# Group statistics moved from the Vector engine to GpSimd, with the Vector, Scalar and Tensor step order rearranged around them

A Trainium2 kernel in raw Bass, reviewed for correctness before it was run.

## The reference

~~~python
import numpy as np
import jax
import jax.numpy as jnp
def _softmax(x, axis=-1):
    return jax.nn.softmax(x, axis=axis)
def _gelu(x):
    return jax.nn.gelu(x, approximate=True)
def _silu(x):
    return jax.nn.silu(x)
def _sigmoid(x):
    return jax.nn.sigmoid(x)
def _layernorm(x, axis=-1, eps=1e-05):
    m = jnp.mean(x, axis=axis, keepdims=True)
    v = jnp.var(x, axis=axis, keepdims=True)
    return (x - m) / jnp.sqrt(v + eps)
def _scatter_add(tgt, idx, src, axis=0):
    return tgt.at[idx].add(src)
def _segment_sum(src, seg, n):
    return jax.ops.segment_sum(src, seg, n)
kernel_name = 'mk_conv_preact_d1_conv_nchw256_r4_735293'
def setup_inputs(seed: int=0):
    np.random.seed(seed)
    _w = jnp.asarray
    def _rec_inputs():
        import jax
        import jax.numpy as jnp
        _gk = jax.random.key(seed)
        x = -0.0002091 + 1 * jax.random.normal(jax.random.fold_in(_gk, 1), (32, 64, 56, 56), jnp.float32)
        return x
    x = _rec_inputs()
    def _L0_conv_setup():
        import jax, jax.numpy as jnp
        import numpy as np
        B, CIN, COUT, H, W, K, KH, KW = (32, 64, 64, 56, 56, 4, 3, 3)
        STRIDE, PAD = ((1, 1), [(1, 1), (1, 1)])
        key = jax.random.key(seed)
        ks = jax.random.split(key, 8)
        s_w = 1.0 / np.sqrt(CIN * KH * KW)
        return {'x': jax.random.normal(ks[0], (B, CIN, H, W), jnp.float32), 'weight': jax.random.normal(ks[1], (K, COUT, CIN, KH, KW), jnp.float32) * s_w, 'bias': jax.random.normal(ks[2], (K, COUT), jnp.float32) * s_w, 'fc1_w': jax.random.normal(ks[3], (K, CIN), jnp.float32) / np.sqrt(CIN), 'fc1_b': jax.random.normal(ks[4], (K,), jnp.float32) * 0.01, 'fc2_w': jax.random.normal(ks[5], (K, K), jnp.float32) / np.sqrt(K), 'fc2_b': jax.random.normal(ks[6], (K,), jnp.float32) * 0.01}
    _L0_conv_all = _L0_conv_setup()
    _L0_conv_in = {k: v for k, v in _L0_conv_all.items() if k in ('weight', 'bias', 'fc1_w', 'fc1_b', 'fc2_w', 'fc2_b')}
    del _L0_conv_all
    return {'x': x, 'L0_conv_weight': _L0_conv_in['weight'], 'L0_conv_bias': _L0_conv_in['bias'], 'L0_conv_fc1_w': _L0_conv_in['fc1_w'], 'L0_conv_fc1_b': _L0_conv_in['fc1_b'], 'L0_conv_fc2_w': _L0_conv_in['fc2_w'], 'L0_conv_fc2_b': _L0_conv_in['fc2_b']}
def reference(x, L0_conv_weight, L0_conv_bias, L0_conv_fc1_w, L0_conv_fc1_b, L0_conv_fc2_w, L0_conv_fc2_b):
    import jax
    import jax.numpy as jnp
    def _L0_conv_ref(x, weight, bias, fc1_w, fc1_b, fc2_w, fc2_b):
        import jax, jax.numpy as jnp
        import numpy as np
        B, CIN, COUT, H, W, K, KH, KW = (32, 64, 64, 56, 56, 4, 3, 3)
        STRIDE, PAD = ((1, 1), [(1, 1), (1, 1)])
        pooled = x.mean(axis=(2, 3))
        a = jax.nn.relu(jnp.einsum('bc,kc->bk', pooled, fc1_w) + fc1_b)
        att = jax.nn.softmax(jnp.einsum('bk,jk->bj', a, fc2_w) + fc2_b, axis=1)
        agg_w = jnp.einsum('bk,koihw->boihw', att, weight)
        agg_b = att @ bias
        def conv_one(xi, wi):
            return jax.lax.conv_general_dilated(xi[None], wi, window_strides=STRIDE, padding=PAD, dimension_numbers=('NCHW', 'OIHW', 'NCHW'))[0]
        out = jax.vmap(conv_one)(x, agg_w)
        return out + agg_b[:, :, None, None]
    def _gn(v, G=32, eps=1e-05):
        B_, C_, H_, W_ = v.shape
        g = v.reshape(B_, G, C_ // G, H_, W_)
        m = jnp.mean(g, axis=(2, 3, 4), keepdims=True)
        s = jnp.var(g, axis=(2, 3, 4), keepdims=True)
        return ((g - m) / jnp.sqrt(s + eps)).reshape(v.shape)
    def _ln_c(v, eps=1e-06):
        m = jnp.mean(v, axis=1, keepdims=True)
        s = jnp.var(v, axis=1, keepdims=True)
        return (v - m) / jnp.sqrt(s + eps)
    def _ln_t(v, eps=1e-05):
        m = jnp.mean(v, axis=-1, keepdims=True)
        s = jnp.var(v, axis=-1, keepdims=True)
        return (v - m) / jnp.sqrt(s + eps)
    def _to_tokens(v):
        B_, C_, H_, W_ = v.shape
        return v.reshape(B_, C_, H_ * W_).transpose(0, 2, 1)
    def _from_tokens(t, like):
        B_, C_, H_, W_ = like.shape
        return t.transpose(0, 2, 1).reshape(B_, C_, H_, W_)
    x = x + _L0_conv_ref(_gn(x), L0_conv_weight, L0_conv_bias, L0_conv_fc1_w, L0_conv_fc1_b, L0_conv_fc2_w, L0_conv_fc2_b)
    return x
_drawn_inputs = setup_inputs
def setup_inputs(seed=0):
    import zlib
    import numpy as np
    out = dict(_drawn_inputs(seed))
    spreads = {}
    factors = {'L0_conv_bias': 3.014,
     'L0_conv_fc1_w': 8.0,
     'L0_conv_fc1_b': 8.0,
     'L0_conv_fc2_w': 8.0,
     'L0_conv_fc2_b': 8.0}
    for name, (base, spread) in spreads.items():
        noise = np.random.default_rng([zlib.crc32(name.encode()), seed]).standard_normal(out[name].shape)
        drawn = base * np.exp(spread * noise) if base else spread * noise
        out[name] = jnp.asarray(drawn.astype(out[name].dtype))
    for name, factor in factors.items():
        out[name] = (out[name] * factor).astype(out[name].dtype)
    return out
~~~

## The kernel before

This version passed the check below.

~~~python
import concourse.bass as bass
from concourse import mybir
from concourse.alu_op_type import AluOpType as ALU
from contextlib import ExitStack
B, C, H, W, K, TAPS = 32, 64, 56, 56, 4, 9
PAIRS = B // 2
P = 2 * C
PIX = H * W
PW = W + 2
PAD = (H + 2) * PW
ROWS = 8
GROUPS = H // ROWS
GN = ROWS * W
TOP = 4 * GN
TAP_ORDER = (0, 1, 2, 6, 8, 3, 4, 5, 7)
CENTRE = TAP_ORDER.index(4)
LO_TAPS = 5
XSCALE = 512.0
WLIMIT = 32000.0
EPS = 1e-5
FC1, BIAS, B1, FC2, B2 = 0, K, 2 * K, 3 * K, 3 * K + K * K
SMALL = B2 + K
W_SEM = 16 * 8
H_SEM = 16 * 4
L_SEM = 16 * 2
O_SEM = 16 * 2
def dynamic_conv(nc, x, w_t, small, out):
    fp32, fp16 = mybir.dt.float32, mybir.dt.float16
    ACT, AX = mybir.ActivationFunctionType, mybir.AxisListType
    x_d = x.rearrange("(p i) c h w -> p (i c) (h w)", i=2)
    out_d = out.rearrange("(p i) c h w -> p (i c) (h w)", i=2)
    ctx = ExitStack()
    with ctx:
        def sb(name, shape, dt=fp32):
            return ctx.enter_context(nc.sbuf_tensor(name, shape, dt))
        def sem(name):
            return ctx.enter_context(nc.semaphore(name))
        x_sb = [sb(f"x{i}", [P, PIX]) for i in range(2)]
        o_sb = [sb(f"o{i}", [P, PIX]) for i in range(2)]
        xh = sb("xh", [P, PAD], fp16)
        xl = sb("xl", [P, PAD], fp16)
        LOW, BELOW, RIGHT = range(3)
        mov = [[sb(f"mov{i}{m}", [P, 3, PAD], fp16) for m in range(2)] for i in range(2)]
        w_sb = sb("w_sb", [P, K, TAPS * C])
        mix = sb("mix", [P, TAPS * C])
        wh = sb("wh", [P, TAPS * C], fp16)
        wl = sb("wl", [P, TAPS * C], fp16)
        st_hi = [[sb(f"st_hi{i}{m}", [P, TAPS * C], fp16) for m in range(2)] for i in range(2)]
        st_lo = [[sb(f"st_lo{i}{m}", [P, LO_TAPS * C], fp16) for m in range(2)] for i in range(2)]
        small_sb = sb("small_sb", [P, SMALL])
        group = sb("group", [P, P])
        image = sb("image", [P, P])
        ones = sb("ones", [P, P])
        eye = sb("eye", [P, C])
        neg_half = sb("neg_half", [P, 1])
        wpart = sb("wpart", [P, 1])
        wmax = sb("wmax", [P, 1])
        stats = sb("stats", [P, GROUPS, 6])
        mv = sb("mv", [P, 2])
        gm = sb("gm", [P, 2])
        dev = sb("dev", [P, 1])
        gvar = sb("gvar", [P, 1])
        var = sb("var", [P, 1])
        root = sb("root", [P, 1])
        newton = sb("newton", [P, 2])
        rstd = sb("rstd", [P, 1])
        sums = sb("sums", [P, K + 1])
        hid = sb("hid", [P, K])
        prod = sb("prod", [P, K, K])
        logit = sb("logit", [P, K])
        logit_b = sb("logit_b", [P, K])
        nmax = sb("nmax", [P, 1])
        ex = sb("ex", [P, K])
        exsum = sb("exsum", [P, 1])
        rsum = sb("rsum", [P, 1])
        bprod = sb("bprod", [P, K])
        bsum = sb("bsum", [P, 1])
        wrange = sb("wrange", [P, 1])
        wrecip = sb("wrecip", [P, 1])
        att = [sb(f"att{i}", [P, K]) for i in range(2)]
        std = [sb(f"std{i}", [P, 1]) for i in range(2)]
        xsc = [sb(f"xsc{i}", [P, 1]) for i in range(2)]
        xof = [sb(f"xof{i}", [P, 1]) for i in range(2)]
        wsc = [sb(f"wsc{i}", [P, 1]) for i in range(2)]
        par = [sb(f"par{i}", [P, 2]) for i in range(2)]
        out_par = [sb(f"out_par{i}", [P, 2]) for i in range(2)]
        acc = [ctx.enter_context(nc.psum_tensor(f"acc{t}", [P, 512], fp32)) for t in range(GROUPS)]
        tiny = ctx.enter_context(nc.psum_tensor("tiny", [P, 512], fp32))
        s_const = sem("s_const")
        s_sel = sem("s_sel")
        s_zero = sem("s_zero")
        s_wpart = sem("s_wpart")
        s_wmax = sem("s_wmax")
        x_top = [sem(f"x_top{i}") for i in range(2)]
        x_bot = [sem(f"x_bot{i}") for i in range(2)]
        dch = sem("dch")
        s_mv = sem("s_mv")
        s_gm = sem("s_gm")
        s_var = sem("s_var")
        s_root = sem("s_root")
        s_norm = sem("s_norm")
        s_sums = sem("s_sums")
        s_fc1 = sem("s_fc1")
        s_logit = sem("s_logit")
        s_exp = sem("s_exp")
        s_par = sem("s_par")
        s_part = sem("s_part")
        s_mix = sem("s_mix")
        s_wh = sem("s_wh")
        s_wl = sem("s_wl")
        s_xn = sem("s_xn")
        s_xh = sem("s_xh")
        s_xl = sem("s_xl")
        s_same = sem("s_same")
        w_in = [sem(f"w_in{i}") for i in range(2)]
        h_in = [sem(f"h_in{i}") for i in range(2)]
        l_in = [sem(f"l_in{i}") for i in range(2)]
        s_conv = sem("s_conv")
        s_outp = sem("s_outp")
        s_res = sem("s_res")
        stored = [sem(f"stored{i}") for i in range(2)]
        def plane(t):
            return t.rearrange("p (r c) -> p r c", c=PW)
        def inner(t, half):
            r0 = half * H // 2
            return plane(t)[:, 1 + r0:1 + r0 + H // 2, 1:1 + W]
        def rows_of(t, half):
            return t.rearrange("p (r c) -> p r c", c=W)[:, half * H // 2:(half + 1) * H // 2, :]
        halves = (slice(0, C), slice(C, P))
        block = ctx.enter_context(nc.Block())
        @block.sync
        def _(sp):
            def load(p, i):
                sp.dma_start(x_sb[i][:, 0:TOP], x_d[p, :, 0:TOP]).then_inc(x_top[i], 16)
                sp.dma_start(x_sb[i][:, TOP:PIX], x_d[p, :, TOP:PIX]).then_inc(x_bot[i], 16)
            def spread_weights(p, i):
                sp.wait_ge(s_wh, p + 1)
                for m in range(2):
                    for half in halves:
                        sp.dma_start(st_hi[i][m][half, :], wh[halves[m], :]).then_inc(w_in[i], 16)
                sp.wait_ge(s_wl, p + 1)
                for m in range(2):
                    own, other = halves[m], halves[1 - m]
                    sp.dma_start(st_lo[i][m][own, :], wl[own, 0:LO_TAPS * C]).then_inc(w_in[i], 16)
                    sp.dma_start(st_lo[i][m][other, 0:(LO_TAPS - 1) * C],
                                 wl[own, LO_TAPS * C:TAPS * C]).then_inc(w_in[i], 16)
            def spread_high(p, i, free):
                sp.wait_ge(s_xh, 2 * (p + 1))
                if free:
                    sp.wait_ge(s_conv, GROUPS * (p - 1))
                for kind, shift in ((BELOW, PW), (RIGHT, 1)):
                    for m in range(2):
                        own, other = halves[m], halves[1 - m]
                        sp.dma_start(mov[i][m][other, kind, 0:PAD - shift],
                                     xh[own, shift:PAD]).then_inc(h_in[i], 16)
            def spread_low(p, i):
                sp.wait_ge(s_xl, 2 * (p + 1))
                for m in range(2):
                    own, other = halves[m], halves[1 - m]
                    sp.dma_start(mov[i][m][other, LOW, :], xl[own, :]).then_inc(l_in[i], 16)
            def store_top(p, i):
                sp.wait_ge(s_res, GROUPS * p + TOP // GN)
                sp.dma_start(out_d[p, :, 0:TOP], o_sb[i][:, 0:TOP]).then_inc(stored[i], 16)
            def store_bottom(p, i):
                sp.wait_ge(s_res, GROUPS * (p + 1))
                sp.dma_start(out_d[p, :, TOP:PIX], o_sb[i][:, TOP:PIX]).then_inc(stored[i], 16)
            def step(p, i, more, free=True):
                spread_high(p, i, free)
                spread_low(p, i)
                if more:
                    load(p + 2, i)
                spread_weights(p, i)
                store_top(p - 1, 1 - i)
                store_bottom(p - 1, 1 - i)
            sp.dma_start(x_sb[0][:, 0:TOP], x_d[0, :, 0:TOP]).then_inc(x_top[0], 16)
            sp.dma_start(x_sb[0][:, TOP:PIX], x_d[0, :, TOP:PIX]).then_inc(x_bot[0], 16)
            sp.dma_start(small_sb[:], small).then_inc(s_const, 16)
            for half in halves:
                sp.dma_start(w_sb[half, :, :], w_t).then_inc(s_const, 16)
            load(1, 1)
            spread_high(0, 0, free=False)
            spread_low(0, 0)
            load(2, 0)
            spread_weights(0, 0)
            step(1, 1, True, free=False)
            with sp.Fori(1, PAIRS // 2 - 1) as q:
                step(2 * q, 0, True)
                step(2 * q + 1, 1, True)
            step(PAIRS - 2, 0, False)
            step(PAIRS - 1, 1, False)
            store_top(PAIRS - 1, 1)
            store_bottom(PAIRS - 1, 1)
            for i in range(2):
                sp.wait_ge(stored[i], O_SEM * PAIRS // 2)
        @block.gpsimd
        def _(pool):
            nc.gpsimd.memset(group[:], 0.5)
            nc.gpsimd.memset(image[:], 1.0)
            nc.gpsimd.memset(ones[:], 1.0)
            nc.gpsimd.memset(eye[:], 0.0)
            nc.gpsimd.memset(neg_half[:], -0.5).then_inc(s_sel, 1)
            pool.wait_ge(s_sel, 1)
            pairs_of = group[:].rearrange("k (g j) -> k g j", j=2)
            nc.gpsimd.affine_select(out=pairs_of, in_=pairs_of, compare_op=ALU.is_ge, fill=0.0, base=0,
                                    pattern=[[-2, P // 2], [0, 2]], channel_multiplier=1).then_inc(s_sel, 1)
            pool.wait_ge(s_sel, 2)
            nc.gpsimd.affine_select(out=pairs_of, in_=pairs_of, compare_op=ALU.is_ge, fill=0.0, base=1,
                                    pattern=[[2, P // 2], [0, 2]], channel_multiplier=-1).then_inc(s_sel, 1)
            low = image[:, 0:C]
            nc.gpsimd.affine_select(out=low, in_=low, compare_op=ALU.is_ge, fill=0.0, base=C - 1,
                                    pattern=[[0, C]], channel_multiplier=-1)
            high = image[:, C:P]
            nc.gpsimd.affine_select(out=high, in_=high, compare_op=ALU.is_ge, fill=0.0, base=-C,
                                    pattern=[[0, C]], channel_multiplier=1)
            nc.gpsimd.affine_select(out=eye[:], in_=eye[:], compare_op=ALU.not_equal, fill=1.0, base=0,
                                    pattern=[[-1, C]], channel_multiplier=1).then_inc(s_sel, 1)
            pool.wait_ge(s_sel, 4)
            nc.gpsimd.affine_select(out=eye[:], in_=eye[:], compare_op=ALU.not_equal, fill=1.0, base=-C,
                                    pattern=[[-1, C]], channel_multiplier=1).then_inc(s_sel, 1)
            pool.wait_ge(s_wpart, 1)
            nc.gpsimd.partition_all_reduce(wmax[:], wpart[:], P, bass.bass_isa.ReduceOp.max).then_inc(s_wmax, 1)
            with pool.Fori(0, PAIRS) as p:
                pool.wait_ge(s_var, p + 1)
                nc.gpsimd.tensor_tensor(root[:], var[:], neg_half[:], ALU.pow).then_inc(s_root, 1)
        @block.vector
        def _(dve):
            LINKS = 17
            def link(n, ins):
                ins.then_inc(dch, 1)
                dve.wait_ge(dch, n)
            def channel_stats(p, i, nth):
                n = LINKS * p
                for t in range(GROUPS):
                    if t == 0:
                        dve.wait_ge(x_top[i], 16 * nth)
                    if t == TOP // GN:
                        dve.wait_ge(x_bot[i], 16 * nth)
                    last = nc.vector.bn_stats(stats[:, t, :], x_sb[i][:, t * GN:(t + 1) * GN])
                link(n + 1, last)
            def channel_moments():
                nc.vector.bn_aggr(mv[:], stats[:]).then_inc(s_mv, 1)
            def group_stats(p, i):
                n = LINKS * p
                dve.wait_ge(s_gm, p + 1)
                link(n + 2, nc.vector.tensor_copy(gm[:], tiny[:, 0:2]))
                link(n + 3, nc.vector.tensor_tensor(dev[:], mv[:, 0:1], gm[:, 0:1], ALU.subtract))
                link(n + 4, nc.vector.scalar_tensor_tensor(out=gvar[:], in0=dev[:], scalar=dev[:], in1=gm[:, 1:2],
                                                           op0=ALU.mult, op1=ALU.add))
                nc.vector.tensor_scalar(var[:], gvar[:], EPS, None, ALU.add).then_inc(s_var, 1)
                dve.wait_ge(s_root, p + 1)
                link(n + 5, nc.vector.scalar_tensor_tensor(out=newton[:, 0:1], in0=root[:], scalar=root[:],
                                                           in1=var[:], op0=ALU.mult, op1=ALU.mult))
                link(n + 6, nc.vector.tensor_scalar(newton[:, 1:2], newton[:, 0:1], -0.5, 1.5, ALU.mult, ALU.add))
                link(n + 7, nc.vector.tensor_tensor(rstd[:], root[:], newton[:, 1:2], ALU.mult))
                nc.vector.tensor_scalar(std[i][:], var[:], rstd[:], None, ALU.mult)
                nc.vector.tensor_scalar(sums[:, K:K + 1], var[:], rstd[:], None, ALU.mult)
                nc.vector.tensor_scalar(sums[:, 0:K], small_sb[:, FC1:FC1 + K], dev[:], rstd[:],
                                        ALU.mult, ALU.mult).then_inc(s_sums, 1)
                nc.vector.tensor_scalar(xsc[i][:], rstd[:], XSCALE, None, ALU.mult)
                nc.vector.tensor_scalar(xof[i][:], gm[:, 0:1], rstd[:], -XSCALE,
                                        ALU.mult, ALU.mult).then_inc(s_norm, 1)
            def logits(p, i):
                n = LINKS * p
                dve.wait_ge(s_fc1, p + 1)
                nc.vector.tensor_scalar(wrange[:], tiny[:, 2 + K:3 + K], wmax[:], None, ALU.add)
                link(n + 8, nc.vector.tensor_tensor(hid[:], tiny[:, 2:2 + K], small_sb[:, B1:B1 + K], ALU.add))
                fc2 = small_sb[:, FC2:FC2 + K * K].rearrange("p (j k) -> p j k", k=K)
                link(n + 9, nc.vector.scalar_tensor_tensor(
                    out=prod[:], in0=hid[:].unsqueeze(1).to_broadcast([P, K, K]), scalar=0.0, in1=fc2,
                    op0=ALU.max, op1=ALU.mult))
                link(n + 10, nc.vector.tensor_reduce(logit[:], prod[:], AX.X, ALU.add))
                link(n + 11, nc.vector.tensor_tensor(logit_b[:], logit[:], small_sb[:, B2:B2 + K], ALU.add))
                nc.vector.tensor_reduce(nmax[:], logit_b[:], AX.X, ALU.max, negate=True).then_inc(s_logit, 1)
                link(n + 12, nc.vector.reciprocal(wrecip[:], wrange[:]))
                nc.vector.tensor_scalar(wsc[i][:], wrecip[:], WLIMIT, None, ALU.mult)
                nc.vector.tensor_scalar(par[i][:, 0:1], wrange[:], 1.0 / (WLIMIT * XSCALE), None, ALU.mult)
            def softmax(p, i):
                n = LINKS * p
                dve.wait_ge(s_exp, p + 1)
                link(n + 13, nc.vector.tensor_reduce(exsum[:], ex[:], AX.X, ALU.add))
                link(n + 14, nc.vector.reciprocal(rsum[:], exsum[:]))
                link(n + 15, nc.vector.tensor_scalar(att[i][:], ex[:], rsum[:], None, ALU.mult))
                link(n + 16, nc.vector.tensor_tensor(bprod[:], att[i][:], small_sb[:, BIAS:BIAS + K], ALU.mult))
                link(n + 17, nc.vector.tensor_reduce(bsum[:], bprod[:], AX.X, ALU.add))
                nc.vector.tensor_tensor(par[i][:, 1:2], bsum[:], gm[:, 0:1], ALU.add).then_inc(s_par, 1)
            def mixture(p, i):
                dve.wait_ge(s_par, p + 1)
                for k in range(K):
                    share = dict(out=mix[:], in0=w_sb[:, k, :])
                    if k == 0:
                        last = nc.vector.tensor_scalar(**share, scalar1=att[i][:, 0:1], scalar2=None, op0=ALU.mult)
                    else:
                        last = nc.vector.scalar_tensor_tensor(**share, scalar=att[i][:, k:k + 1], in1=mix[:],
                                                              op0=ALU.mult, op1=ALU.add)
                    last.then_inc(s_part, 1)
                    dve.wait_ge(s_part, K * p + k + 1)
                centre = mix[:, CENTRE * C:(CENTRE + 1) * C]
                nc.vector.scalar_tensor_tensor(out=centre, in0=eye[:], scalar=std[i][:], in1=centre,
                                               op0=ALU.mult, op1=ALU.add).then_inc(s_mix, 1)
            def low_weights(p, i, before):
                dve.wait_ge(s_wh, p + 1)
                if before is not None:
                    dve.wait_ge(w_in[1 - i], W_SEM * before)
                nc.vector.scalar_tensor_tensor(out=wl[:], in0=mix[:], scalar=wsc[i][:], in1=wh[:],
                                               op0=ALU.mult, op1=ALU.subtract).then_inc(s_wl, 1)
            def low_inputs(p, i, before):
                if before is not None:
                    dve.wait_ge(l_in[1 - i], L_SEM * before)
                for half in range(2):
                    dve.wait_ge(s_xh, 2 * p + half + 1)
                    nc.vector.tensor_tensor(inner(xl, half), rows_of(x_sb[i], half),
                                            inner(xh, half), ALU.subtract).then_inc(s_xl, 1)
            def keep_params(p, i, free):
                if free:
                    dve.wait_ge(s_res, GROUPS * (p - 1))
                nc.vector.tensor_copy(out_par[i][:], par[i][:]).then_inc(s_outp, 1)
            def copy_high(p, i, m, free):
                if free:
                    dve.wait_ge(s_conv, GROUPS * (p - 1))
                own = halves[m]
                for kind in (LOW, BELOW, RIGHT):
                    last = nc.vector.tensor_copy(mov[i][m][own, kind, :].bitcast(fp32), xh[own, :].bitcast(fp32))
                last.then_inc(s_same, 1)
            def step(p, i, nth, before, free=True, more=True):
                low_inputs(p, i, before)
                copy_high(p, i, 0, free)
                copy_high(p, i, 1, free)
                mixture(p, i)
                if more:
                    channel_stats(p + 1, 1 - i, nth)
                keep_params(p, i, free)
                if more:
                    channel_moments()
                low_weights(p, i, before)
                if more:
                    group_stats(p + 1, 1 - i)
                    logits(p + 1, 1 - i)
                    softmax(p + 1, 1 - i)
            nc.vector.memset(xh[:].bitcast(fp32), 0.0)
            nc.vector.memset(xl[:].bitcast(fp32), 0.0)
            for i in range(2):
                for m in range(2):
                    last = nc.vector.memset(st_lo[i][m][halves[1 - m], (LO_TAPS - 1) * C:LO_TAPS * C], 0.0)
            last.then_inc(s_zero, 1)
            dve.wait_ge(s_const, 16 * 3)
            nc.vector.tensor_reduce(wpart[:], w_sb[:], AX.XY, ALU.max,
                                    apply_absolute_value=True).then_inc(s_wpart, 1)
            channel_stats(0, 0, 1)
            channel_moments()
            group_stats(0, 0)
            dve.wait_ge(s_wmax, 1)
            logits(0, 0)
            softmax(0, 0)
            step(0, 0, 1, None, free=False)
            step(1, 1, 2, 1, free=False)
            with dve.Fori(1, PAIRS // 2 - 1) as q:
                step(2 * q, 0, q + 1, q)
                step(2 * q + 1, 1, q + 2, q + 1)
            step(PAIRS - 2, 0, PAIRS // 2, PAIRS // 2 - 1)
            step(PAIRS - 1, 1, None, PAIRS // 2, more=False)
        @block.scalar
        def _(act):
            def normalise(p, i):
                act.wait_ge(s_norm, p + 1)
                for half in range(2):
                    v = rows_of(x_sb[i], half)
                    nc.scalar.activation(v, v, ACT.Identity, bias=xof[i][:], scale=xsc[i][:]).then_inc(s_xn, 1)
            def high_weights(p, i, before):
                act.wait_ge(s_mix, p + 1)
                if before is not None:
                    act.wait_ge(w_in[1 - i], W_SEM * before)
                nc.scalar.activation(wh[:], mix[:], ACT.Copy, scale=wsc[i][:]).then_inc(s_wh, 1)
            def high_inputs(p, i, before):
                if before is not None:
                    act.wait_ge(s_same, 2 * p)
                    act.wait_ge(h_in[1 - i], H_SEM * before)
                for half in range(2):
                    act.wait_ge(s_xn, 2 * p + half + 1)
                    nc.scalar.activation(inner(xh, half), rows_of(x_sb[i], half), ACT.Copy).then_inc(s_xh, 1)
            def exponentials(p):
                act.wait_ge(s_logit, p + 1)
                nc.scalar.activation(ex[:], logit_b[:], ACT.Exp, bias=nmax[:]).then_inc(s_exp, 1)
            def results(p, i, t, before):
                if t == 0:
                    act.wait_ge(s_outp, p + 1)
                    if before is not None:
                        act.wait_ge(stored[i], O_SEM * before)
                act.wait_ge(s_conv, GROUPS * p + t + 1)
                nc.scalar.activation(o_sb[i][:, t * GN:(t + 1) * GN], acc[t][:, 0:GN], ACT.Identity,
                                     bias=out_par[i][:, 1:2], scale=out_par[i][:, 0:1]).then_inc(s_res, 1)
            def step(p, i, before, res_before=None, last=True, more=True):
                high_weights(p, i, before)
                if last:
                    for t in range(GROUPS - 2):
                        results(p - 1, 1 - i, t, res_before)
                if more:
                    normalise(p + 1, 1 - i)
                if last:
                    results(p - 1, 1 - i, GROUPS - 2, res_before)
                if more:
                    exponentials(p + 1)
                    high_inputs(p + 1, 1 - i, nth(p, before, i))
                if last:
                    results(p - 1, 1 - i, GROUPS - 1, res_before)
            def nth(p, before, i):
                if before is None:
                    return 1
                return before + 1 if i == 0 else before
            act.wait_ge(s_zero, 1)
            normalise(0, 0)
            exponentials(0)
            high_inputs(0, 0, None)
            step(0, 0, None, last=False)
            step(1, 1, 1)
            step(2, 0, 1)
            with act.Fori(1, PAIRS // 2 - 1) as q:
                step(2 * q + 1, 1, q + 1, q)
                step(2 * q + 2, 0, q + 1, q)
            step(PAIRS - 1, 1, PAIRS // 2, PAIRS // 2 - 1, more=False)
            for t in range(GROUPS):
                results(PAIRS - 1, 1, t, PAIRS // 2 - 1)
        @block.tensor
        def _(pe):
            def group_means(p):
                pe.wait_ge(s_mv, p + 1)
                nc.tensor.matmul(tiny[:, 0:2], group[:], mv[:], start=True, stop=True).then_inc(s_gm, 1)
            def image_sums(p):
                pe.wait_ge(s_sums, p + 1)
                nc.tensor.matmul(tiny[:, 2:3 + K], image[:], sums[:], start=True, stop=True).then_inc(s_fc1, 1)
            def convolve(p, i, t, free):
                if free:
                    pe.wait_ge(s_res, GROUPS * (p - 1) + t + 1)
                blocks = [(st_hi, n, LOW, tap // 3, tap % 3) for n, tap in enumerate(TAP_ORDER)]
                blocks += [(st_lo, n, BELOW, 0, n) for n in range(3)]
                blocks += [(st_lo, 3, RIGHT, 2, 0), (st_lo, 4, LOW, 2, 2)]
                for n, (st, slot, kind, kh, kw) in enumerate(blocks):
                    for m in range(2):
                        r0 = t * ROWS + kh
                        last = nc.tensor.matmul(acc[t][halves[m], 0:GN], st[i][m][:, slot * C:(slot + 1) * C],
                                                plane(mov[i][m][:, kind, :])[:, r0:r0 + ROWS, kw:kw + W],
                                                start=n == 0, stop=n == len(blocks) - 1)
                last.then_inc(s_conv, 1)
            def step(p, i, nth, free=True, more=True):
                pe.wait_ge(w_in[i], W_SEM * nth)
                pe.wait_ge(h_in[i], H_SEM * nth)
                pe.wait_ge(l_in[i], L_SEM * nth)
                pe.wait_ge(s_same, 2 * (p + 1))
                for t in range(GROUPS):
                    convolve(p, i, t, free)
                    if more and t == 3:
                        group_means(p + 2)
                    if more and t == 5:
                        image_sums(p + 2)
            pe.wait_ge(s_sel, 5)
            for p in range(2):
                group_means(p)
                image_sums(p)
            step(0, 0, 1, free=False)
            step(1, 1, 1)
            with pe.Fori(1, PAIRS // 2 - 1) as q:
                step(2 * q, 0, q + 1)
                step(2 * q + 1, 1, q + 1)
            step(PAIRS - 2, 0, PAIRS // 2, more=False)
            step(PAIRS - 1, 1, PAIRS // 2, more=False)
def kernel(x, L0_conv_weight, L0_conv_bias, L0_conv_fc1_w, L0_conv_fc1_b, L0_conv_fc2_w, L0_conv_fc2_b):
    import numpy as np
    import concourse.bacc as bacc
    from concourse.bass_utils import run_bass_kernel_spmd
    w = np.asarray(L0_conv_weight).reshape(K, C, C, TAPS)[..., list(TAP_ORDER)]
    arrays = {
        "x": np.ascontiguousarray(x),
        "w_t": np.ascontiguousarray(w.transpose(2, 0, 3, 1).reshape(C, K, TAPS * C)),
        "small": np.ascontiguousarray(np.concatenate([
            np.tile(np.asarray(L0_conv_fc1_w).T, (2, 1)),
            np.tile(np.asarray(L0_conv_bias).T, (2, 1)),
            np.tile(np.asarray(L0_conv_fc1_b)[None], (P, 1)),
            np.tile(np.asarray(L0_conv_fc2_w).reshape(1, K * K), (P, 1)),
            np.tile(np.asarray(L0_conv_fc2_b)[None], (P, 1)),
        ], axis=1)),
    }
    nc = bacc.Bacc("TRN2", target_bir_lowering=False, num_devices=1)
    ins = [nc.dram_tensor(n, a.shape, mybir.dt.from_np(a.dtype), kind="ExternalInput").ap()
           for n, a in arrays.items()]
    out = nc.dram_tensor("out", (B, C, H, W), mybir.dt.float32, kind="ExternalOutput").ap()
    dynamic_conv(nc, *ins, out)
    r = run_bass_kernel_spmd(nc, [arrays], core_ids=[0])
    return r.results[0]["out"]
~~~

## The change

The change takes the chain of tiny per-pair operations that turns channel moments into `rstd`, `std`, `xsc`, `xof` and `sums` off the busy Vector engine and runs it on GpSimd. The Scalar engine copies the group means out of PSUM into `gm`, because GpSimd cannot read PSUM. The Vector, Scalar and Tensor engines' `step` is reordered so that the statistics of the next pair start early and their latency hides behind mixing, copies, result evacuation and convolution. The arithmetic stays the same, with the constants held in a small `consts` tile.

~~~diff
--- before.py
+++ after.py
@@ -51,19 +51,23 @@
         group = sb("group", [P, P])
         image = sb("image", [P, P])
         ones = sb("ones", [P, P])
         eye = sb("eye", [P, C])
-        neg_half = sb("neg_half", [P, 1])
+        CONSTS = (EPS, -0.5, 1.5, XSCALE, -XSCALE)
+        consts = sb("consts", [P, len(CONSTS)])
         wpart = sb("wpart", [P, 1])
         wmax = sb("wmax", [P, 1])
         stats = sb("stats", [P, GROUPS, 6])
         mv = sb("mv", [P, 2])
         gm = sb("gm", [P, 2])
         dev = sb("dev", [P, 1])
+        dev2 = sb("dev2", [P, 1])
         gvar = sb("gvar", [P, 1])
+        pooled = sb("pooled", [P, 1])
+        noff = sb("noff", [P, 1])
         var = sb("var", [P, 1])
         root = sb("root", [P, 1])
-        newton = sb("newton", [P, 2])
+        newton = sb("newton", [P, 4])
         rstd = sb("rstd", [P, 1])
         sums = sb("sums", [P, K + 1])
         hid = sb("hid", [P, K])
         prod = sb("prod", [P, K, K])
@@ -95,10 +99,10 @@
         x_bot = [sem(f"x_bot{i}") for i in range(2)]
         dch = sem("dch")
         s_mv = sem("s_mv")
         s_gm = sem("s_gm")
-        s_var = sem("s_var")
-        s_root = sem("s_root")
+        s_gcopy = sem("s_gcopy")
+        pch = sem("pch")
         s_norm = sem("s_norm")
         s_sums = sem("s_sums")
         s_fc1 = sem("s_fc1")
         s_logit = sem("s_logit")
@@ -118,8 +122,11 @@
         s_conv = sem("s_conv")
         s_outp = sem("s_outp")
         s_res = sem("s_res")
         stored = [sem(f"stored{i}") for i in range(2)]
+        def const(value):
+            n = CONSTS.index(value)
+            return consts[:, n:n + 1]
         def plane(t):
             return t.rearrange("p (r c) -> p r c", c=PW)
         def inner(t, half):
             r0 = half * H // 2
@@ -197,9 +204,11 @@
             nc.gpsimd.memset(group[:], 0.5)
             nc.gpsimd.memset(image[:], 1.0)
             nc.gpsimd.memset(ones[:], 1.0)
             nc.gpsimd.memset(eye[:], 0.0)
-            nc.gpsimd.memset(neg_half[:], -0.5).then_inc(s_sel, 1)
+            for n, value in enumerate(CONSTS):
+                last = nc.gpsimd.memset(consts[:, n:n + 1], value)
+            last.then_inc(s_sel, 1)
             pool.wait_ge(s_sel, 1)
             pairs_of = group[:].rearrange("k (g j) -> k g j", j=2)
             nc.gpsimd.affine_select(out=pairs_of, in_=pairs_of, compare_op=ALU.is_ge, fill=0.0, base=0,
                                     pattern=[[-2, P // 2], [0, 2]], channel_multiplier=1).then_inc(s_sel, 1)
@@ -218,14 +227,41 @@
             nc.gpsimd.affine_select(out=eye[:], in_=eye[:], compare_op=ALU.not_equal, fill=1.0, base=-C,
                                     pattern=[[-1, C]], channel_multiplier=1).then_inc(s_sel, 1)
             pool.wait_ge(s_wpart, 1)
             nc.gpsimd.partition_all_reduce(wmax[:], wpart[:], P, bass.bass_isa.ReduceOp.max).then_inc(s_wmax, 1)
-            with pool.Fori(0, PAIRS) as p:
-                pool.wait_ge(s_var, p + 1)
-                nc.gpsimd.tensor_tensor(root[:], var[:], neg_half[:], ALU.pow).then_inc(s_root, 1)
+            CHAIN = 12
+            def link(n, ins):
+                ins.then_inc(pch, 1)
+                pool.wait_ge(pch, n)
+            def group_stats(p, i):
+                n = CHAIN * p
+                tt = nc.gpsimd.tensor_tensor
+                pool.wait_ge(s_gcopy, p + 1)
+                link(n + 1, tt(dev[:], mv[:, 0:1], gm[:, 0:1], ALU.subtract))
+                link(n + 2, tt(dev2[:], dev[:], dev[:], ALU.mult))
+                link(n + 3, tt(gvar[:], dev2[:], gm[:, 1:2], ALU.add))
+                link(n + 4, tt(var[:], gvar[:], const(EPS), ALU.add))
+                link(n + 5, tt(root[:], var[:], const(-0.5), ALU.pow))
+                link(n + 6, tt(newton[:, 0:1], root[:], root[:], ALU.mult))
+                link(n + 7, tt(newton[:, 1:2], newton[:, 0:1], var[:], ALU.mult))
+                link(n + 8, tt(newton[:, 2:3], newton[:, 1:2], const(-0.5), ALU.mult))
+                link(n + 9, tt(newton[:, 3:4], newton[:, 2:3], const(1.5), ALU.add))
+                link(n + 10, tt(rstd[:], root[:], newton[:, 3:4], ALU.mult))
+                tt(std[i][:], var[:], rstd[:], ALU.mult)
+                tt(sums[:, K:K + 1], var[:], rstd[:], ALU.mult)
+                tt(xsc[i][:], rstd[:], const(XSCALE), ALU.mult)
+                link(n + 11, tt(pooled[:], dev[:], rstd[:], ALU.mult))
+                tt(sums[:, 0:K], small_sb[:, FC1:FC1 + K], pooled[:].to_broadcast([P, K]),
+                   ALU.mult).then_inc(s_sums, 1)
+                link(n + 12, tt(noff[:], gm[:, 0:1], const(-XSCALE), ALU.mult))
+                tt(xof[i][:], noff[:], rstd[:], ALU.mult).then_inc(s_norm, 1)
+            pool.wait_ge(s_const, 16 * 3)
+            with pool.Fori(0, PAIRS // 2) as q:
+                group_stats(2 * q, 0)
+                group_stats(2 * q + 1, 1)
         @block.vector
         def _(dve):
-            LINKS = 17
+            LINKS = 11
             def link(n, ins):
                 ins.then_inc(dch, 1)
                 dve.wait_ge(dch, n)
             def channel_stats(p, i, nth):
@@ -238,51 +274,31 @@
                     last = nc.vector.bn_stats(stats[:, t, :], x_sb[i][:, t * GN:(t + 1) * GN])
                 link(n + 1, last)
             def channel_moments():
                 nc.vector.bn_aggr(mv[:], stats[:]).then_inc(s_mv, 1)
-            def group_stats(p, i):
-                n = LINKS * p
-                dve.wait_ge(s_gm, p + 1)
-                link(n + 2, nc.vector.tensor_copy(gm[:], tiny[:, 0:2]))
-                link(n + 3, nc.vector.tensor_tensor(dev[:], mv[:, 0:1], gm[:, 0:1], ALU.subtract))
-                link(n + 4, nc.vector.scalar_tensor_tensor(out=gvar[:], in0=dev[:], scalar=dev[:], in1=gm[:, 1:2],
-                                                           op0=ALU.mult, op1=ALU.add))
-                nc.vector.tensor_scalar(var[:], gvar[:], EPS, None, ALU.add).then_inc(s_var, 1)
-                dve.wait_ge(s_root, p + 1)
-                link(n + 5, nc.vector.scalar_tensor_tensor(out=newton[:, 0:1], in0=root[:], scalar=root[:],
-                                                           in1=var[:], op0=ALU.mult, op1=ALU.mult))
-                link(n + 6, nc.vector.tensor_scalar(newton[:, 1:2], newton[:, 0:1], -0.5, 1.5, ALU.mult, ALU.add))
-                link(n + 7, nc.vector.tensor_tensor(rstd[:], root[:], newton[:, 1:2], ALU.mult))
-                nc.vector.tensor_scalar(std[i][:], var[:], rstd[:], None, ALU.mult)
-                nc.vector.tensor_scalar(sums[:, K:K + 1], var[:], rstd[:], None, ALU.mult)
-                nc.vector.tensor_scalar(sums[:, 0:K], small_sb[:, FC1:FC1 + K], dev[:], rstd[:],
-                                        ALU.mult, ALU.mult).then_inc(s_sums, 1)
-                nc.vector.tensor_scalar(xsc[i][:], rstd[:], XSCALE, None, ALU.mult)
-                nc.vector.tensor_scalar(xof[i][:], gm[:, 0:1], rstd[:], -XSCALE,
-                                        ALU.mult, ALU.mult).then_inc(s_norm, 1)
             def logits(p, i):
                 n = LINKS * p
                 dve.wait_ge(s_fc1, p + 1)
                 nc.vector.tensor_scalar(wrange[:], tiny[:, 2 + K:3 + K], wmax[:], None, ALU.add)
-                link(n + 8, nc.vector.tensor_tensor(hid[:], tiny[:, 2:2 + K], small_sb[:, B1:B1 + K], ALU.add))
+                link(n + 2, nc.vector.tensor_tensor(hid[:], tiny[:, 2:2 + K], small_sb[:, B1:B1 + K], ALU.add))
                 fc2 = small_sb[:, FC2:FC2 + K * K].rearrange("p (j k) -> p j k", k=K)
-                link(n + 9, nc.vector.scalar_tensor_tensor(
+                link(n + 3, nc.vector.scalar_tensor_tensor(
                     out=prod[:], in0=hid[:].unsqueeze(1).to_broadcast([P, K, K]), scalar=0.0, in1=fc2,
                     op0=ALU.max, op1=ALU.mult))
-                link(n + 10, nc.vector.tensor_reduce(logit[:], prod[:], AX.X, ALU.add))
-                link(n + 11, nc.vector.tensor_tensor(logit_b[:], logit[:], small_sb[:, B2:B2 + K], ALU.add))
+                link(n + 4, nc.vector.tensor_reduce(logit[:], prod[:], AX.X, ALU.add))
+                link(n + 5, nc.vector.tensor_tensor(logit_b[:], logit[:], small_sb[:, B2:B2 + K], ALU.add))
                 nc.vector.tensor_reduce(nmax[:], logit_b[:], AX.X, ALU.max, negate=True).then_inc(s_logit, 1)
-                link(n + 12, nc.vector.reciprocal(wrecip[:], wrange[:]))
+                link(n + 6, nc.vector.reciprocal(wrecip[:], wrange[:]))
                 nc.vector.tensor_scalar(wsc[i][:], wrecip[:], WLIMIT, None, ALU.mult)
                 nc.vector.tensor_scalar(par[i][:, 0:1], wrange[:], 1.0 / (WLIMIT * XSCALE), None, ALU.mult)
             def softmax(p, i):
                 n = LINKS * p
                 dve.wait_ge(s_exp, p + 1)
-                link(n + 13, nc.vector.tensor_reduce(exsum[:], ex[:], AX.X, ALU.add))
-                link(n + 14, nc.vector.reciprocal(rsum[:], exsum[:]))
-                link(n + 15, nc.vector.tensor_scalar(att[i][:], ex[:], rsum[:], None, ALU.mult))
-                link(n + 16, nc.vector.tensor_tensor(bprod[:], att[i][:], small_sb[:, BIAS:BIAS + K], ALU.mult))
-                link(n + 17, nc.vector.tensor_reduce(bsum[:], bprod[:], AX.X, ALU.add))
+                link(n + 7, nc.vector.tensor_reduce(exsum[:], ex[:], AX.X, ALU.add))
+                link(n + 8, nc.vector.reciprocal(rsum[:], exsum[:]))
+                link(n + 9, nc.vector.tensor_scalar(att[i][:], ex[:], rsum[:], None, ALU.mult))
+                link(n + 10, nc.vector.tensor_tensor(bprod[:], att[i][:], small_sb[:, BIAS:BIAS + K], ALU.mult))
+                link(n + 11, nc.vector.tensor_reduce(bsum[:], bprod[:], AX.X, ALU.add))
                 nc.vector.tensor_tensor(par[i][:, 1:2], bsum[:], gm[:, 0:1], ALU.add).then_inc(s_par, 1)
             def mixture(p, i):
                 dve.wait_ge(s_par, p + 1)
                 for k in range(K):
@@ -321,21 +337,21 @@
                 for kind in (LOW, BELOW, RIGHT):
                     last = nc.vector.tensor_copy(mov[i][m][own, kind, :].bitcast(fp32), xh[own, :].bitcast(fp32))
                 last.then_inc(s_same, 1)
             def step(p, i, nth, before, free=True, more=True):
+                if more:
+                    channel_stats(p + 1, 1 - i, nth)
+                keep_params(p, i, free)
+                if more:
+                    channel_moments()
+                mixture(p, i)
                 low_inputs(p, i, before)
                 copy_high(p, i, 0, free)
+                low_weights(p, i, before)
+                if more:
+                    logits(p + 1, 1 - i)
                 copy_high(p, i, 1, free)
-                mixture(p, i)
-                if more:
-                    channel_stats(p + 1, 1 - i, nth)
-                keep_params(p, i, free)
-                if more:
-                    channel_moments()
-                low_weights(p, i, before)
-                if more:
-                    group_stats(p + 1, 1 - i)
-                    logits(p + 1, 1 - i)
+                if more:
                     softmax(p + 1, 1 - i)
             nc.vector.memset(xh[:].bitcast(fp32), 0.0)
             nc.vector.memset(xl[:].bitcast(fp32), 0.0)
             for i in range(2):
@@ -346,9 +362,8 @@
             nc.vector.tensor_reduce(wpart[:], w_sb[:], AX.XY, ALU.max,
                                     apply_absolute_value=True).then_inc(s_wpart, 1)
             channel_stats(0, 0, 1)
             channel_moments()
-            group_stats(0, 0)
             dve.wait_ge(s_wmax, 1)
             logits(0, 0)
             softmax(0, 0)
             step(0, 0, 1, None, free=False)
@@ -376,8 +391,11 @@
                     act.wait_ge(h_in[1 - i], H_SEM * before)
                 for half in range(2):
                     act.wait_ge(s_xn, 2 * p + half + 1)
                     nc.scalar.activation(inner(xh, half), rows_of(x_sb[i], half), ACT.Copy).then_inc(s_xh, 1)
+            def group_copy(p):
+                act.wait_ge(s_gm, p + 1)
+                nc.scalar.activation(gm[:], tiny[:, 0:2], ACT.Copy).then_inc(s_gcopy, 1)
             def exponentials(p):
                 act.wait_ge(s_logit, p + 1)
                 nc.scalar.activation(ex[:], logit_b[:], ACT.Exp, bias=nmax[:]).then_inc(s_exp, 1)
             def results(p, i, t, before):
@@ -388,26 +406,32 @@
                 act.wait_ge(s_conv, GROUPS * p + t + 1)
                 nc.scalar.activation(o_sb[i][:, t * GN:(t + 1) * GN], acc[t][:, 0:GN], ACT.Identity,
                                      bias=out_par[i][:, 1:2], scale=out_par[i][:, 0:1]).then_inc(s_res, 1)
             def step(p, i, before, res_before=None, last=True, more=True):
+                def out(*banks):
+                    if last:
+                        for t in banks:
+                            results(p - 1, 1 - i, t, res_before)
+                out(0)
+                if more:
+                    group_copy(p + 1)
                 high_weights(p, i, before)
-                if last:
-                    for t in range(GROUPS - 2):
-                        results(p - 1, 1 - i, t, res_before)
+                out(1, 2)
                 if more:
                     normalise(p + 1, 1 - i)
-                if last:
-                    results(p - 1, 1 - i, GROUPS - 2, res_before)
+                out(3)
                 if more:
                     exponentials(p + 1)
+                out(4, 5)
+                if more:
                     high_inputs(p + 1, 1 - i, nth(p, before, i))
-                if last:
-                    results(p - 1, 1 - i, GROUPS - 1, res_before)
+                out(6)
             def nth(p, before, i):
                 if before is None:
                     return 1
                 return before + 1 if i == 0 else before
             act.wait_ge(s_zero, 1)
+            group_copy(0)
             normalise(0, 0)
             exponentials(0)
             high_inputs(0, 0, None)
             step(0, 0, None, last=False)
@@ -446,11 +470,11 @@
                 pe.wait_ge(l_in[i], L_SEM * nth)
                 pe.wait_ge(s_same, 2 * (p + 1))
                 for t in range(GROUPS):
                     convolve(p, i, t, free)
+                    if more and t == 1:
+                        group_means(p + 2)
                     if more and t == 3:
-                        group_means(p + 2)
-                    if more and t == 5:
                         image_sums(p + 2)
             pe.wait_ge(s_sel, 5)
             for p in range(2):
                 group_means(p)
~~~

## The check

The check is the build for the chip, then a run in the instruction-level simulator with its race detector on. The run must end, and the outputs must be finite and agree with the reference within bounds. The ways it can end:

A. it passes
B. a data race: two accesses to the same memory (SBUF, PSUM or DRAM) that nothing orders, a PSUM bank conflict among them
C. a semaphore race: a wait that different increments can meet, or an increment or clear that is not ordered with a wait and can change what the wait sees
D. deadlock or hang: instructions wait on each other for ever, whether the build finds the cycle, the simulator stops, or the run times out
E. NaN or inf turns up in an output or on the way
F. wrong values: finite, but they differ from the reference by more than the check allows
G. a read of memory that was never written or still holds another tile's data, or an access out of bounds
H. the build refuses the kernel: no space, an operand or instruction that the hardware rules do not allow, or a check of the builder such as low-precision accumulation
I. the chip stops the program with an error

## The review, before the run

**Counts.**
- GpSimd links run `n + 1` to `n + 12`, and `CHAIN = 12`.
- Vector links are 1 (stats), 2–6 (logits) and 7–11 (softmax), and `LINKS = 11`.
- The pool loop covers 16 pairs in 8 trips.
- Scalar results cover banks 0; 1,2; 3; 4,5; 6, which is all seven.

**`tiny` (PSUM).** `group_copy(p)` reads it after `s_gm`. The next PE write to the bank, `image_sums(p)`, waits for `s_sums`, which GpSimd raises only after `s_gcopy`. `logits(p)` reads it before `channel_moments(p+1)` in Vector order, and `group_means(p+1)` waits for that `s_mv`. No PE, ACT or DVE accesses overlap.

**`gm`.** The late GpSimd read is `noff`, which follows the `s_sums` increment. ACT waited for `s_norm` in `normalise(p)` before it reaches `group_copy(p+1)`, so the overwrite is ordered. The Vector read in `softmax(p)` precedes the `s_mv` increment that gates the next copy.

**`mv`, `sums`, `std`, `xsc`, `xof`, `rstd`.** Vector's rewrite of `mv` follows its `s_fc1` wait in `logits(p)`, and `s_fc1` is behind `s_sums`; each other rewrite is behind `s_gcopy`. That in turn is behind PE's previous `image_sums`, ACT's previous `normalise`, or Vector's earlier `mixture`. Read-after-write inside GpSimd is linked. `small_sb` is covered by `pool.wait_ge(s_const, 16 * 3)` and `consts` by `s_sel`.

**Deadlock.** PE in step p stops after bank 1 for `s_mv >= p+3`. Vector step p+1 supplies it after `keep_params`, which needs `s_res >= 7p`. ACT step p supplies that using only PE step p-1. `image_sums(p+2)` after bank 3 needs `group_copy(p+2)`, which follows `out(0)` of pair p; bank 0 is already done. `out(3)` sits before `exponentials`, and bank 3 is convolved before `image_sums`. The start-up and final steps also close.

**Numerics and build.** The same formula is split into more fp32 operations. The operands are `[P,1]` and `[P,K]` slices and a step-0 broadcast. GpSimd touches no PSUM.

**`par` and `out_par`: the least trusted place.** `softmax(p)` ends with `nc.vector.tensor_tensor(par[i][:, 1:2], bsum[:], gm[:, 0:1], ALU.add).then_inc(s_par, 1)`. The only wait on that semaphore is `dve.wait_ge(s_par, p + 1)` at the head of `mixture`. In the old step, `mixture` ran before `keep_params`, so the copy `nc.vector.tensor_copy(out_par[i][:], par[i][:])` was ordered. The new step runs `keep_params` before `mixture`.

For p = 0..14 another wait replaces it. `channel_stats(p + 1, ...)` issues seven `bn_stats` and its `link(n + 1, last)` waits for the last one. Vector completes in order, so the `par` write is finished.

The final call is `step(PAIRS - 1, 1, None, PAIRS // 2, more=False)`, which skips `channel_stats`. The Vector sequence there is:
1. the `par[1][:, 1:2]` write, raising `s_par` to 16;
2. `dve.wait_ge(s_res, GROUPS * (p - 1))`, that is 98;
3. the read of `par[1]`.

The count of 98 means the results of pairs 0..13 are evacuated. ACT raises it in its step 14 without waiting for anything after `exponentials(15)`, so it does not follow the `softmax(15)` write. Nothing orders the write and the read, and they are adjacent Vector instructions.

The Trainium skill's "VectorE: DVE Perf Modes" page says that the drain between Vector operations does not make a same-engine read-after-write safe and that a semaphore is needed. The kernel's own `link` and `s_part` waits follow that rule everywhere else.

The value would probably be right in simulated time. A detector that works by ordering should still report it.

Chances: A 0.12, B 0.79, C 0.02, D 0.03, E 0.005, F 0.015, G 0.005, H 0.01, I 0.005.

Forecast: B.

## The result

The version failed with a data race.

~~~text
RaceCondition: Single-core race (core 0)
READ(par1) without proper synchronization with prior op WRITE(par1) which is DVE instruction #600, but this READ is only synchronized with DVE instructions through #599.
Prior Instruction I-907 : DVE TensorTensor wait:S[dch]>=176 out=[dt.float32@par1_set+1:[[2, 128], [1, 1]]] in=[dt.float32@bsum_set:[[1, 128], [1, 1]], dt.float32@gm_set:[[2, 128], [1, 1]]] op=AluOpType.add  update:S[s_par]++1
Current Instruction I-909 : DVE TensorCopy wait:S[s_res]>=98 out=[dt.float32@out_par1_set:[[2, 128], [1, 2]]] in=[dt.float32@par1_set:[[2, 128], [1, 2]]]  update:S[s_outp]++1
~~~

## The repair

A later version passed the same check. Against the failing version:

~~~diff
--- before.py
+++ after.py
@@ -300,7 +300,6 @@
                 link(n + 11, nc.vector.tensor_reduce(bsum[:], bprod[:], AX.X, ALU.add))
                 nc.vector.tensor_tensor(par[i][:, 1:2], bsum[:], gm[:, 0:1], ALU.add).then_inc(s_par, 1)
             def mixture(p, i):
-                dve.wait_ge(s_par, p + 1)
                 for k in range(K):
                     share = dict(out=mix[:], in0=w_sb[:, k, :])
                     if k == 0:
@@ -327,6 +326,7 @@
                     nc.vector.tensor_tensor(inner(xl, half), rows_of(x_sb[i], half),
                                             inner(xh, half), ALU.subtract).then_inc(s_xl, 1)
             def keep_params(p, i, free):
+                dve.wait_ge(s_par, p + 1)
                 if free:
                     dve.wait_ge(s_res, GROUPS * (p - 1))
                 nc.vector.tensor_copy(out_par[i][:], par[i][:]).then_inc(s_outp, 1)
~~~

## Which parts matter

Each of these was run through the same check:

- only the part of the repair at lines 303 to 303 (from `dve.wait_ge(s_par, p + 1)`) of the failing version: failed with a data race, as before
- only the part of the repair at lines 330 to 330 (from `if free:`) of the failing version: passed the check

## Why

The fault comes from the new order inside the Vector engine's `step`, together with the one call that takes the `more=False` path.

`softmax(p, i)` ends with the write `nc.vector.tensor_tensor(par[i][:, 1:2], bsum[:], gm[:, 0:1], ALU.add).then_inc(s_par, 1)`. `keep_params` reads the whole of that tile with `nc.vector.tensor_copy(out_par[i][:], par[i][:])`. In the failing version `keep_params` has no wait on `s_par`. The only such wait is `dve.wait_ge(s_par, p + 1)` at the head of `mixture`.

Before the change, `step` called `mixture` before `keep_params`, so this wait also covered the later copy. After the change `keep_params` runs ahead of `mixture`, and the wait comes too late for it.

For pairs 0 to 14 another wait stands in. `channel_stats(p + 1, ...)` is issued between the write and the copy, and its `link(n + 1, last)` waits for a later Vector instruction to complete. `step(PAIRS - 1, 1, None, PAIRS // 2, more=False)` skips `channel_stats`, so nothing stands in there.

The numbers in the message identify that call:
- The write waits for `S[dch]>=176`. With `LINKS = 11` and p = 15, n is 165 and n + 11 is 176. That wait covers the reduction into `bsum`, which fits "only synchronized with DVE instructions through #599". The write to `par1` is #600.
- The read waits for `S[s_res]>=98`. `GROUPS * (p - 1)` is 7 × 14 = 98 for p = 15.

The count of 98 does not order the write indirectly either. ACT raises it with `out(6)` in its step 14. Before that, ACT has waited, in `exponentials(15)`, for `s_logit` to reach 16 and, in `high_inputs(15)`, for `s_same` to reach 30. On Vector, both the `nmax` reduction that raises `s_logit` and `copy_high(14, 1)`, which raises `s_same` to 30, come before `softmax(15)`. ACT therefore passes on no knowledge of the `par` write.

The repair has two parts, and they were run separately. Adding `dve.wait_ge(s_par, p + 1)` at the head of `keep_params` passed alone. Removing the same line from `mixture` alone failed with a data race, as before. The added wait is therefore the cure, and the removal is tidying. In `step`, `keep_params` now always precedes `mixture` on the same engine, so a second wait on the same count adds nothing.

This is a real cure and does not merely silence the check. The wait is on the increment attached to the producing instruction, so the copy cannot start before the write has completed. `softmax(p)` raises `s_par` to p + 1 earlier in the same engine's code, so the wait can always be met.

Because that single line passes, the check found no other fault in the changed code. The runs do not show whether the copy actually read an old value. The detector stopped on missing order, and no comparison of outputs is shown.

## On a chip

It could do harm: the Trainium skill's page "VectorE: DVE Perf Modes" says consecutive Vector instructions with no semaphore between them were measured to read stale data in the cases it lists. If the copy read stale data here, the last pair's bias would be the one left in `par[1]` from pair 13. By the code, the wait for `s_res` of 98 may often delay the copy long enough to hide this, but nothing guarantees it. No run on a chip is shown.

## The review in hindsight

The review forecast the right letter and named the exact pair of instructions. The deciding step was to ask what replaces the `s_par` wait once `keep_params` precedes `mixture`, and then to follow the `more=False` call: "The final call is `step(PAIRS - 1, 1, None, PAIRS // 2, more=False)`, which skips `channel_stats`." It also derived the count of 98 that the tool printed.

One supporting claim is inaccurate if read as ACT's program order: that ACT raises 98 "without waiting for anything after `exponentials(15)`". `high_inputs(15)` lies between them and contains `act.wait_ge(s_same, 2 * p)`, which is a wait for `copy_high(14, 1)` on Vector. The conclusion survives only because the new `step` calls `copy_high(p, i, 1, free)` before `softmax`. Had that order been the other way round, ACT's wait would have ordered the write, so this position needed checking.

## What to carry to other kernels

When calls inside a step are reordered, list for each wait every later access that it silently covered, and check that each still has a wait ahead of it that covers it. Trace the prologue and the last trip separately: a conditional part skipped there may have been the only thing ordering two accesses. Put the wait in the function that does the read, since neighbouring instructions on the Vector engine also need a semaphore for a read after a write.
